# A change to a kernel

A Trainium2 kernel in raw Bass. Each change is traced through the code before it is run; then its result is given, and at the end why.

## The inputs

From the reference program:

~~~python
kernel_name = 'mk_flamingo_gated_d2_seqx_r2_7758e7'
~~~

The reference program's inputs, by name, type and shape:

~~~text
x: float32 [2, 2048, 512]
ctx_1024: float32 [2, 154, 512]
mask_BxS2_ik0: int32 [2, 154]
g_xattn: float32 [2]
g_ffn: float32 [2]
L0_xattn_Wq: float32 [512, 512]
L0_xattn_bq: float32 [512]
L0_xattn_Wk: float32 [512, 512]
L0_xattn_bk: float32 [512]
L0_xattn_Wv: float32 [512, 512]
L0_xattn_bv: float32 [512]
L0_xattn_Wo: float32 [512, 512]
L0_xattn_bo: float32 [512]
L0_ffn_W: float32 [8, 512, 512]
L0_ffn_b: float32 [8, 512]
L0_ffn_logits: float32 [8]
L0_ffn_u: float32 [8]
L1_xattn_Wq: float32 [512, 512]
L1_xattn_bq: float32 [512]
L1_xattn_Wk: float32 [512, 512]
L1_xattn_bk: float32 [512]
L1_xattn_Wv: float32 [512, 512]
L1_xattn_bv: float32 [512]
L1_xattn_Wo: float32 [512, 512]
L1_xattn_bo: float32 [512]
L1_ffn_w1: float32 [2048, 512]
L1_ffn_b1: float32 [2048]
L1_ffn_w2: float32 [512, 2048]
L1_ffn_b2: float32 [512]
~~~

## The kernel

This version passes the check below. Parts that the changes do not touch are left out, as marked.

~~~python
from contextlib import ExitStack
import numpy as np
import concourse.bass as bass
from concourse import mybir
FP32 = mybir.dt.float32
FP32R = mybir.dt.float32r
BF16 = mybir.dt.bfloat16
I32 = mybir.dt.int32
U32 = mybir.dt.uint32
ALU = mybir.AluOpType
ACT = mybir.ActivationFunctionType
AX = mybir.AxisListType
P = 128
B, S, D = 2, 2048, 512
KEYS = 154
HEADS = 16
HD = D // HEADS
F = 2048
OPS = 8
LAYERS = 2
CH = D // P
HPG = P // HD
TOK = 512
SUB = TOK // P
TILES = B * S // P
STEPS_B = S // TOK
STEPS = B * STEPS_B
# ... lines 28 to 30 left out
FC = F // P
# ... lines 32 to 35 left out
Q_EPS = 1e-8
MAGIC = 12582912.0
CREDIT = 1
# ... lines 39 to 42 left out
DRAIN = {16: [("Q", 2)], 17: [("Q", 3)], 19: [("PV", 3)], 20: [("WO", 0)], 21: [("WO", 1)], 22: [("WO", 2)],
         23: [("WO", 3)]}
OF_BEFORE = (("Q", 2), ("Q", 3), ("PV", 3), ("WO", 0), ("WO", 1), ("WO", 2), ("WO", 3))
OF_NEXT = (("XT", 0), ("XT", 1), ("XT", 2), ("XT", 3), ("Q", 0), ("Q", 1))
def select(table, leave_out):
    events, uses, his = {}, 0, 0
    for k in sorted(table):
        events[k] = []
        for kind, i in table[k]:
            if (kind, i) not in leave_out:
                events[k].append((kind, i, uses, his))
                uses, his = uses + 1, his + (kind != "WO")
    return events, uses, his
EVENTS = {"first": select(WINDOW, OF_BEFORE),
          "full": select(WINDOW, ()),
          "last": select(WINDOW, OF_NEXT),
          "drain": select(DRAIN, ()),
          "end": select(DRAIN, (("Q", 2), ("Q", 3)))}
CARRIED = ("PV", 2, -1, -1)
KV_USES, KV_HIS = CH + 2, CH
PROLOGUE = 2 * CH
FULL_USES, FULL_HIS = EVENTS["full"][1:]
DENSE = [("OUT", 0), ("XT", 0), ("XT", 1), ("OUT", 1), ("XT", 2), ("XT", 3), ("OUT", 2), ("OUT", 3)]
# ... lines 66 to 72 stand in the diff
            return ctx.enter_context(nc.sbuf_tensor(name, shape, dt))
        def sem(name):
            return ctx.enter_context(nc.semaphore(name))
        wa_hi = sb("wa_hi", [P, CH, D], FP32R)
        wa_lo = sb("wa_lo", [P, CH, D], FP32R)
        wo_hi = sb("wo_hi", [P, CH, D], FP32R)
        wo_lo = sb("wo_lo", [P, CH, D], FP32R)
        k_hi = sb("k_hi", [P, CH, HPG * KEYS], FP32R)
        k_lo = sb("k_lo", [P, CH, HPG * KEYS], FP32R)
        v_main = sb("v_main", [P, D], FP32)
        v_rem = sb("v_rem", [P, CH, P], FP32)
        xt_hi = sb("xt_hi", [P, CH, TOK], FP32R)
        xt_lo = sb("xt_lo", [P, CH, TOK], FP32R)
        ot_hi = sb("ot_hi", [P, CH, TOK], FP32R)
        ot_lo = sb("ot_lo", [P, CH, TOK], FP32R)
        q_hi = sb("q_hi", [P, CH, TOK], FP32R)
        q_lo = sb("q_lo", [P, CH, TOK], FP32R)
        xn = sb("xn", [P, SUB, D], FP32)
# ... lines 91 to 93 left out
        pT = sb("pT", [P, HPG + 1, TOK], FP32)
# ... lines 95 to 100 left out
        stats = sb("stats", [P, SUB, 6], FP32)
        meanvar = sb("meanvar", [P, SUB, 2], FP32)
        vareps = sb("vareps", [P, SUB], FP32)
        rstd = sb("rstd", [P, SUB], FP32)
# ... lines 105 to 113 left out
        ps = ctx.enter_context(nc.psum_tensor("ps", [P, 8, 512], FP32))
        consts = sem("consts")
        zeroed = sem("zeroed")
        small_in = sem("small_in")
# ... lines 118 to 134 left out
        a_free = sem("a_free")
# ... lines 136 to 162 left out
        def tile_of(n):
            return flat(X[:, bass.ds(n, 1), :])
# ... lines 165 to 189 left out
        def layer_program(eng, l, kv, prologue, units):
            def one(kind, b, step):
# ... lines 192 to 208 left out
        def schedule(kind):
            events = EVENTS[kind][0]
            draining = kind in ("drain", "end")
# ... lines 212 to 219 left out
        def _(sp):
# ... lines 221 to 251 left out
            idx = sp.value_load(gidx[0:1, 0:1], min_val=0, max_val=OPS - 1)
# ... lines 253 to 263 left out
        def _(pool):
# ... lines 265 to 293 left out
            def units(l, b, step, a, h, kind, a_static):
                ks, draining, carried, _ = schedule(kind)
# ... lines 296 to 318 left out
        def _(act):
# ... lines 320 to 345 left out
            def exps(l, unit0, k, carried):
                act.wait_ge(pn_done, unit0 + ((k - 1 if carried else max(k - 1, 0)) + CREDIT))
                for h in range(HPG):
                    if l == 0:
                        if h == 0:
                            act.wait_ge(max_done, unit0 + (k + 1))
                        src = sc[:, k % 2, h, :]
                    else:
                        if h % 2 == 0:
                            act.wait_ge(max_done, unit0 * 2 + (2 * k + h // 2 + 1 - STEPS * UNITS))
                        src = score_bank(2 * k + h // 2)[:, (h % 2) * KEYS:(h % 2 + 1) * KEYS]
# ... lines 357 to 369 left out
            def event(l, kind, i, bank, use):
                if kind == "XT":
                    upper(use, bank, xt_hi[:, i, :])
                elif kind == "Q":
                    upper(use, bank, q_hi[:, i, :], bias_cols[:, 3 * l, i:i + 1])
                elif kind == "PV":
                    upper(use, bank, ot_hi[:, i, :], bias_cols[:, 3 * l + 2, i:i + 1])
            def kv(l, b):
                a0, _ = at["kv", l, b]
                for g in range(CH):
                    act.wait_ge(a_full, a0 + g + 1)
                    act.activation(k_tmp[:, g, :], work(a0 + g)[:, 0:KEYS], ACT.Identity, scale=SCALE,
                                   bias=bk_scaled[:, l, g:g + 1]).then_inc(k_tmp_done, 1)
# ... lines 383 to 394 left out
            def units(l, b, step, a, h, kind, a_static):
                unit0 = (step + l * STEPS) * UNITS
                ks, draining, carried, events_of = schedule(kind)
# ... lines 398 to 422 left out
        def _(dve):
# ... lines 424 to 450 left out
            def lower_of_weights(n, done, pairs):
                dve.wait_ge(raw_in, n)
                for j, (dst, src, hi) in enumerate(pairs):
                    dve.wait_ge(split_hi, done + j + 1)
                    dve.tensor_tensor(dst, src, hi.bitcast(FP32), ALU.subtract).then_inc(split_lo, 1)
            def statistics(n, which):
                for s in which:
                    dve.bn_stats(stats[:, s, :], tile_of(n + s)).then_inc(stats_done, 1)
            def aggregates(ln):
                dve.wait_ge(stats_done, (ln + 1) * SUB)
                dve.memset(vareps[:, :], LN_EPS)
                for s in range(SUB):
                    dve.bn_aggr(meanvar[:, s, :], stats[:, s, :]).then_inc(aggr_done, 1)
            def normalised(ln, n, which):
                for s in which:
                    if s == 0:
                        dve.wait_ge(rstd_done, ln + 1)
                    dve.tensor_scalar(xn[:, s, :], tile_of(n + s), meanvar[:, s, 0:1], rstd[:, s:s + 1],
                                      ALU.subtract, ALU.mult).then_inc(xn_ready, 1)
# ... lines 470 to 473 left out
            def lower(hi_count, bank, dst, hi, bias=None):
                dve.wait_ge(hi_done, hi_count)
                if bias is None:
                    dve.tensor_tensor(dst, bank, hi.bitcast(FP32), ALU.subtract).then_inc(a_free, 1)
                else:
                    dve.scalar_tensor_tensor(out=dst, in0=bank, scalar=bias, in1=hi.bitcast(FP32),
                                             op0=ALU.add, op1=ALU.subtract).then_inc(a_free, 1)
            def residual(use, bank, n, gate_col, pre):
                dve.wait_ge(a_full, use + 1)
                dve.wait_ge(pre_added, pre)
                dve.scalar_tensor_tensor(out=tile_of(n), in0=bank, scalar=gate[:, gate_col:gate_col + 1],
                                         in1=tile_of(n), op0=ALU.mult, op1=ALU.add).then_inc(a_free, 1)
            def maxima(l, b, unit0, k):
                for half in range(2):
                    v = 2 * k + half
                    dve.wait_ge(s_full, unit0 * 2 + (v + 1))
                    bank = score_bank(v).rearrange("p (h k) -> p h k", h=2)
# ... lines 491 to 496 left out
                if l == 0:
                    dve.wait_ge(s_free, unit0 * 2 + (2 * k + 2 + CREDIT))
# ... lines 499 to 505 left out
                    dve.tensor_scalar(nmax[:, k % 2, :], smax[:, k % 2, :], -1.0, None, ALU.mult).then_inc(max_done, 1)
            def reciprocals(l, unit0, k):
                if l == 0:
                    dve.wait_ge(exp_done, unit0 + (k + 1))
                else:
                    dve.wait_ge(s_free, unit0 * 2 + (2 * k + 2 + CREDIT))
                dve.reciprocal(rec[:, k % 2, :], rsum[:, k % 2, :]).then_inc(rec_done, 1)
            def copy_pT(unit0, k):
                g, s = k // SUB, k % SUB
                dve.wait_ge(t_full, unit0 + (k + 1 + CREDIT))
# ... lines 516 to 519 left out
            def event(l, kind, i, bank, use, hi_count, step):
                if kind == "XT":
                    lower(hi_count, work(bank), xt_lo[:, i, :], xt_hi[:, i, :])
                elif kind == "Q":
                    lower(hi_count, work(bank), q_lo[:, i, :], q_hi[:, i, :], bias_cols[:, 3 * l, i:i + 1])
                elif kind == "PV":
                    lower(hi_count, work(bank), ot_lo[:, i, :], ot_hi[:, i, :], bias_cols[:, 3 * l + 2, i:i + 1])
                else:
                    residual(use, work(bank), step * SUB + (i - SUB), 2 * l, step * SUB + ((LN[l] - 1) * SUB + i + 1))
            def kv(l, b):
                a0, h0 = at["kv", l, b]
                for g in range(CH):
# ... lines 532 to 536 left out
                    i.then_inc(a_free, 1)
                dve.wait_ge(a_full, a0 + CH + 1)
                dve.tensor_copy(v_main[:, :], work(a0 + CH)).then_inc(a_free, 1)
# ... lines 540 to 544 left out
                i.then_inc(a_free, 1)
            def prologue(l):
# ... lines 547 to 553 left out
                for i in range(PROLOGUE):
                    event(l, "XT" if i < CH else "Q", i % CH, a0 + i, a0 + i, h0 + i + 1, 0)
            def units(l, b, step, a, h, kind, a_static):
                unit0 = (step + l * STEPS) * UNITS
                ks, draining, carried, events_of = schedule(kind)
                ln, n_next = step + (LN[l] + 1), (step + 1) * SUB
                for k in ks:
                    if not draining:
                        maxima(l, b, unit0, k)
# ... lines 563 to 569 stand in the diff
                        if k < 2:
                            statistics(n_next, (2 * k, 2 * k + 1))
                        if k == 1:
                            aggregates(ln)
                        if k in (2, 3):
                            normalised(ln, n_next, (2 * k - 4, 2 * k - 3))
                if (l, kind, b) == (0, "first", 0):
                    dve.wait_ge(x_in1, 16)
            layer_program(dve, 0, kv, prologue, units)
            dve.wait_ge(a_free, at["dense start"][0])
# ... lines 580 to 587 left out
            def dense_step(step, a, h, j, turned, norm):
                hi = 0
                for n, (kind, i) in enumerate(DENSE if turned else [e for e in DENSE if e[0] == "OUT"]):
# ... lines 591 to 615 left out
        def _(pe):
            pe.sem_inc(t_full, CREDIT)
            pe.wait_ge(consts, 4)
            def three_passes(out, pairs):
                n = 3 * len(pairs)
                j = 0
                for (w_hi, w_lo), (m_hi, m_lo) in pairs:
                    for w, m in ((w_hi, m_hi), (w_hi, m_lo), (w_lo, m_hi)):
                        last = nc.tensor.matmul(out, w, m, start=(j == 0), stop=(j == n - 1))
                        j += 1
                return last
            def transposes(bank, c, ln):
                for s in range(SUB):
                    if c == 0 and s == 0:
                        pe.wait_ge(xn_ready, (ln + 1) * SUB)
                    last = nc.tensor.transpose(work(bank)[:, s * P:(s + 1) * P], xn[:, s, c * P:(c + 1) * P], ident[:, :])
                last.then_inc(a_full, 1)
# ... lines 633 to 640 left out
            def values(bank, g):
                nc.tensor.matmul(work(bank), v_rem[:, g, :], pT[:, HPG, :], start=True, stop=False, skip_group_check=True)
                for h in range(HPG):
                    last = nc.tensor.matmul(work(bank)[h * HD:(h + 1) * HD, :],
                                            v_main[:, (g * HPG + h) * HD:(g * HPG + h + 1) * HD], pT[:, h, :],
                                            start=False, stop=(h == HPG - 1), skip_group_check=True)
                last.then_inc(a_full, 1)
            def kv(l, b):
                a0, _ = at["kv", l, b]
                pe.wait_ge(raw_in, (48, 128, 192, 272)[l * B + b])
                for g in range(CH):
                    if a0 + g >= 2:
                        pe.wait_ge(a_free, a0 + g - 1)
                    for c in range(CH):
                        last = nc.tensor.matmul(work(a0 + g)[:, 0:KEYS], raw_a[:, c, g * P:(g + 1) * P],
                                                ctx_t[:, c, :], start=(c == 0), stop=(c == CH - 1))
                    last.then_inc(a_full, 1)
                pe.wait_ge(a_free, a0 + CH - 1)
                for c in range(CH):
                    last = nc.tensor.matmul(work(a0 + CH), ctx_t[:, c, 0:P], raw_b[:, c, :],
                                            start=(c == 0), stop=(c == CH - 1))
                last.then_inc(a_full, 1)
                pe.wait_ge(a_free, a0 + CH)
                for h in range(HPG):
                    for c in range(CH):
                        last = nc.tensor.matmul(
# ... lines 667 to 669 left out
                last.then_inc(a_full, 1)
            def prologue(l):
                a0, _ = at["prologue", l]
                for c in range(CH):
                    pe.wait_ge(a_free, a0 + c - 1)
                    transposes(c, c, LN[l])
                pe.wait_ge(a_free, a0 + CH)
                pe.wait_ge(split_lo, 3 * l + 1)
                for m in range(CH):
                    pe.wait_ge(a_free, a0 + CH + max(m - 1, 0))
                    queries(m, m)
            def units(l, b, step, a, h, kind, a_static):
                unit0 = (step + l * STEPS) * UNITS
                group0 = (step + l * STEPS) * CH
                ks, draining, carried, events_of = schedule(kind)
                if (kind, b) == ("first", 0):
                    pe.wait_ge(split_lo, 3 * l + 2)
                for k in ks:
                    if not draining:
                        g, s = k // SUB, k % SUB
                        q = slice(s * P, (s + 1) * P)
                        if k == 0:
                            pe.wait_ge(a_free, a - 2 if carried else a)
                        for half in range(2):
                            v = 2 * k + half
                            pe.wait_ge(s_free, unit0 * 2 + ((v - 3 if carried else max(v - 3, 0)) + CREDIT))
# ... lines 696 to 698 left out
                    for name, i, use, _ in events_of(k):
                        pe.wait_ge(a_free, a + (use if (name, i) == ("WO", 0) else use - 1))
                        bank = a_static + use
# ... lines 702 to 707 left out
                        else:
                            back = 1 if i == CH - 1 and not draining else 0
                            pe.wait_ge(ptm_out, unit0 + ((i + 1) * SUB - back * UNITS + CREDIT))
                            pe.wait_ge(ptr_out, group0 + (i + 1 - back * CH + CREDIT))
                            values(bank, i)
                    t = k - LAG_T
                    if (carried or t >= 0) and t < UNITS:
                        pe.wait_ge(pn_done, unit0 + (t + 1 + CREDIT))
                        pe.wait_ge(ptm_out, unit0 + (t + CREDIT))
                        s = t % SUB
                        if s == 0:
                            pe.wait_ge(ptr_out, group0 + (t // SUB + CREDIT))
                        nc.tensor.transpose(PTR[:, s * P:(s + 1) * P], pn_rem[:, t % 2, :], ident[:, :])
                        for h in range(HPG):
                            i = nc.tensor.transpose(PTM[:, h * P:(h + 1) * P], pn_main[:, t % 2, h, :], ident[:, :])
# ... lines 723 to 725 left out
            for c in range(CH):
                pe.wait_ge(a_free, a0 + c - 1)
# ... lines 728 to 730 left out
            def dense_step(step, a, j, turned):
                for n, (kind, i) in enumerate(DENSE if turned else [e for e in DENSE if e[0] == "OUT"]):
                    pe.wait_ge(a_free, a + (0 if n == 0 else n - 1))
# ... lines 734 to 736 left out
                        out_rows(n, i, hi_bufs[j], lo_bufs[j], wa_hi, wa_lo)
            a0, _ = at["dense"]
            with pe.Fori(0, (STEPS - 2) // 2) as it:
                for j in range(2):
                    dense_step(it * 2 + j, it * (2 * DENSE_USES) + (a0 + j * DENSE_USES), j, True)
            kv(1, 0)
            a0, _ = at["dense end"]
# ... lines 744 to 752 stand in the diff
            return ctx.enter_context(nc.sbuf_tensor(name, shape, dt))
        def sem(name):
            return ctx.enter_context(nc.semaphore(name))
        xq_t = sb("xq_t", [P, CH, B * S], BF16)
        w1_t = sb("w1_t", [P, CH, F], BF16)
        w2_t = sb("w2_t", [P, FC, D], BF16)
        raw = sb("raw", [P, FC, D], FP32)
        h_relu = sb("h_relu", [P, HB, TOK], FP32)
        rounded = sb("rounded", [P, 2, D], BF16)
        diag = sb("diag", [P, P], FP32)
# ... lines 763 to 776 stand in the diff
        col = sb("col", [P, 12, FC], FP32)
        one = sb("one", [P, 16], FP32)
        b1_c = sb("b1_c", [P, FC], FP32)
        b2_r = sb("b2_r", [P, D], FP32)
        s2_r = sb("s2_r", [P, D], FP32)
        row_tmp = sb("row_tmp", [P, 3, D], FP32)
        gate_raw = sb("gate_raw2", [P, 4], FP32)
        gate = sb("gate2", [P, 4], FP32)
        ps = ctx.enter_context(nc.psum_tensor("ps2", [P, 8, 512], FP32))
        consts = sem("q_consts")
        w1_in = sem("q_w1_in")
        w2_in = sem("q_w2_in")
# ... lines 789 to 798 stand in the diff
        aggr_done = sem("q_aggr")
        rstd_done = sem("q_rstd")
# ... lines 801 to 810 stand in the diff
        rows_done = sem("q_rows")
        h_full = sem("q_hf")
        h_relued = sem("q_hr")
        h_rounded = sem("q_hi")
        o_full = sem("q_of")
        o_scaled = sem("q_os")
        o_done = sem("q_od")
        pre_added = sem("q_pre")
# ... lines 819 to 837 stand in the diff
                sp.dma_start(ov[:, bass.ds(it * SUB, SUB), :], X[:, bass.ds(it * SUB, SUB), :]).then_inc(stored, 16)
            sp.wait_ge(stored, 16 * STEPS)
        @block.gpsimd
        def _(pool):
            pool.memset(ones[:, :], 1.0).then_inc(consts, 1)
            pool.memset(magic[:, :], MAGIC).then_inc(consts, 1)
            pool.memset(neg_half[:, :], -0.5).then_inc(consts, 1)
            pool.tensor_copy(ident_b[:, :], ident[:, :]).then_inc(consts, 1)
            pool.wait_ge(consts, 3)
            pool.wait_ge(aggr_done, 1)
            pool.tensor_scalar(vareps[:, :], meanvar[:, :, 1], LN_EPS, None, ALU.add).then_inc(rstd_done, 1)
            pool.wait_ge(rstd_done, 1)
            pool.tensor_tensor(rstd[:, :], vareps[:, :], neg_half[:, :], ALU.pow).then_inc(rstd_done, 1)
            pool.wait_ge(rows_done, 2)
            with pool.Fori(0, TILES) as n:
                pool.tensor_tensor(tile_of(n), tile_of(n), b2_r[:, :], ALU.add).then_inc(pre_added, 1)
# ... lines 854 to 890 stand in the diff
                    act.wait_ge(h_full, it * FC + (f + 1))
                    act.wait_ge(h_rounded, it * FC + (max(f + 1 - HB, 0) + CREDIT))
                    act.activation(h_relu[:, f % HB, :], ps[:, f % HB, :], ACT.Relu, scale=col[:, 8, f:f + 1],
                                   bias=col[:, 9, f:f + 1]).then_inc(h_relued, 1)
        @block.vector
        def _(dve):
            steps = [0]
            def step(i):
                steps[0] += 1
                i.then_inc(vec, 1)
                dve.wait_ge(vec, steps[0])
            def magic_round(dst, v, tmp, keep):
                step(dve.tensor_scalar(tmp, v, MAGIC, -MAGIC, ALU.add, ALU.add))
                step(dve.tensor_tensor(keep, v, v, ALU.mult))
                step(dve.tensor_scalar(keep, keep, 2.0**44, None, ALU.is_lt))
# ... lines 906 to 977 stand in the diff
            step(dve.tensor_scalar(col[:, 5, :], col[:, 5, :], 0.0, None, ALU.max))
            step(dve.tensor_reduce(one[:, 2:3], col[:, 5, :], axis=AX.X, op=ALU.max))
            maximum_of_partitions(1)
            step(dve.tensor_scalar(one[:, 6:7], one[:, 3:4], Q_EPS, 1.0 / 255.0, ALU.max, ALU.mult))
            step(dve.reciprocal(one[:, 7:8], one[:, 6:7]))
            step(dve.tensor_scalar(col[:, 8, :], sc1, one[:, 7:8], None, ALU.mult))
            dve.tensor_scalar(col[:, 9, :], bq1, one[:, 7:8], None, ALU.mult).then_inc(h_scaled, 1)
            dve.wait_ge(gate_done, 1)
            v2, t2, k2 = (row_tmp[:, j, :] for j in range(3))
            step(dve.tensor_scalar(s2_r[:, :], s2_r[:, :], one[:, 6:7], None, ALU.mult))
            step(dve.reciprocal(v2, s2_r[:, :]))
            step(dve.tensor_tensor(v2, v2, b2_r[:, :], ALU.mult))
            magic_round(v2, v2, t2, k2)
            step(dve.tensor_tensor(v2, v2, s2_r[:, :], ALU.mult))
            dve.tensor_scalar(b2_r[:, :], v2, gate[:, 3:4], None, ALU.mult).then_inc(rows_done, 1)
            dve.tensor_scalar(s2_r[:, :], s2_r[:, :], gate[:, 3:4], None, ALU.mult).then_inc(rows_done, 1)
            dve.wait_ge(rows_done, 2)
            with dve.Fori(0, STEPS) as it:
                for f in range(FC):
                    dve.wait_ge(h_relued, it * FC + (f + 1 + CREDIT))
                    if f == 0:
                        dve.wait_ge(o_full, it * SUB + CREDIT)
                    dve.tensor_scalar(h_q[:, f, :], h_relu[:, f % HB, :], MAGIC, -MAGIC, ALU.add, ALU.add).then_inc(h_rounded, 1)
                for s in range(SUB):
                    dve.wait_ge(o_full, it * SUB + (s + 1 + CREDIT))
                    dve.wait_ge(pre_added, it * SUB + (s + 1))
                    if s >= 2:
                        dve.wait_ge(o_done, it * SUB + (s - 1))
                    dve.tensor_tensor(row_tmp[:, s % 2, :], ps[:, 4 + s % 2, :], s2_r[:, :], ALU.mult).then_inc(o_scaled, 1)
                    dve.wait_ge(o_scaled, it * SUB + (s + 1 + CREDIT))
                    n = it * SUB + s
                    dve.tensor_tensor(tile_of(n), tile_of(n), row_tmp[:, s % 2, :], ALU.add).then_inc(o_done, 1)
        @block.tensor
# ... lines 1011 to 1055 stand in the diff
                    pe.wait_ge(h_relued, it * FC + (max(f + 1 - HB, 0) + CREDIT))
                    h_chunk(f % HB, it, f).then_inc(h_full, 1)
                for s in range(SUB):
                    pe.wait_ge(o_scaled, it * SUB + (max(s - 1, 0) + CREDIT))
                    for f in range(FC):
                        if s == 0:
                            pe.wait_ge(h_rounded, it * FC + (f + 1 + CREDIT))
                        last = nc.tensor.matmul(ps[:, 4 + s % 2, :], h_q[:, f, s * P:(s + 1) * P], w2_t[:, f, :],
                                                start=(f == 0), stop=(f == FC - 1))
                    last.then_inc(o_full, 1)
def flamingo(nc, x, ctxT, mask, gates, cols, rows, weights, W0, logits, u, w1, b1_cols, w2, b2_row, out):
    ctx = ExitStack()
    with ctx:
        def sb(name, shape, dt):
            return ctx.enter_context(nc.sbuf_tensor(name, shape, dt))
        def sem(name):
# ... lines 1072 to 1079 stand in the diff
    nc = bacc.Bacc("TRN2", target_bir_lowering=False, num_devices=1)
    arrays = {}
    def give(name, a):
        a = np.ascontiguousarray(a)
        arrays[name] = a
        return nc.dram_tensor(name, a.shape, mybir.dt.from_np(a.dtype), kind="ExternalInput").ap()
    i = {k: np.asarray(v) for k, v in inputs.items()}
    def columns(name, a):
        return give(name, a.reshape(-1, P).T)
    x = give("x_in", i["x"].reshape(B * S, D))
    ctxT = give("ctx_T", i["ctx_1024"].reshape(B * KEYS, D).T)
    mask = give("mask_in", i["mask_BxS2_ik0"].reshape(B * KEYS))
    gates = give("gates", np.stack([i["g_xattn"], i["g_ffn"]], axis=1).reshape(4))
    cols, rows, weights = [], [], []
    for l in range(LAYERS):
        pre = f"L{l}_xattn_"
        cols.append([columns(f"b{n}{l}", i[pre + "b" + n]) for n in "qkv"])
        rows.append(give(f"bo{l}", i[pre + "bo"]))
        weights.append([give(f"W{n}T{l}", i[pre + "W" + n].T) for n in "qkvo"])
    rows.append(give("b0_in", i["L0_ffn_b"]))
    W0 = give("W0", i["L0_ffn_W"])
    logits = give("logits", i["L0_ffn_logits"].reshape(1, OPS))
    u = give("u", i["L0_ffn_u"].reshape(1, OPS))
    w1, w2 = give("w1", i["L1_ffn_w1"]), give("w2", i["L1_ffn_w2"])
    b1_cols, b2_row = columns("b1_in", i["L1_ffn_b1"]), give("b2_in", i["L1_ffn_b2"])
# ... lines 1105 to 1108 left out
~~~

## The check

Each version is built for the chip and then run in the instruction-level simulator with its race detector on. The run must end, and the outputs must be finite and agree with the reference within bounds. A version can fail by a data race, a semaphore race, a deadlock, NaN or inf, wrong values, a read of memory that it has not written, or a refusal by the build. The simulator fills memory that was never written with NaN and refuses most reads of bytes that still belong to an earlier tile.

## Change 1, to the kernel above

~~~diff
--- before.py
+++ after.py
@@ -66,7 +66,7 @@
 DENSE_USES = len(DENSE)
 def flat(ap):
     return ap.rearrange("p a n -> p (a n)")
-def attention_layers(nc, x, ctxT, mask, gates, cols, rows, weights, W0, logits, u, X, ident):
+def attention_layers(nc, x, ctxT, mask, gates, cols, rows, weights, W0, logits, u, X, ident, x_stats, row_max):
     ctx = ExitStack()
     with ctx:
         def sb(name, shape, dt):
@@ -563,7 +563,13 @@
                     if (carried or k >= 1) and k - 1 < UNITS:
                         reciprocals(l, unit0, k - 1)
                     for name, i, use, hi in events_of(k - 1):
-                        event(l, name, i, a_static + use, a + use, h + (hi + 1), step + 1 if draining else step)
+                        of = step + 1 if draining else step
+                        event(l, name, i, a_static + use, a + use, h + (hi + 1), of)
+                        if (l, name) == (1, "WO"):
+                            n = of * SUB + (i - SUB)
+                            dve.wait_ge(a_free, a + (use + 1))
+                            dve.tensor_reduce(row_max[:, bass.ds(n, 1)], tile_of(n), axis=AX.X, op=ALU.max)
+                            dve.bn_stats(flat(x_stats[:, bass.ds(n, 1), :]), tile_of(n))
                     if l == 1 and (carried or k >= LAG_T) and k - LAG_T < UNITS:
                         copy_pT(unit0, k - LAG_T)
                     if kind in ("first", "full"):
@@ -744,9 +750,21 @@
             dense_step(STEPS - 2, a0, 0, True)
             dense_step(STEPS - 1, a0 + DENSE_USES, 1, False)
             layer_program(pe, 1, kv, prologue, units)
-def quantised_ffn(nc, w1, b1_cols, w2, b2_row, gates, out, X, ident):
-    PIECES = 2 * FC
+def quantised_ffn(nc, w1, b1_cols, w2, b2_row, gates, out, X, ident, x_stats, row_max):
     HB = 4
+    PAIRS = FC // 2
+    PAIR_BANKS = (0, 1, 2, 0, 1, 2, 0, 1)
+    PAIR_CREDIT = 3
+    FIRST_JOBS = [("x", i) for i in range(SUB)] + [("w1", i) for i in range(SUB)]
+    rest = [("w1", i) for i in range(SUB, FC)] + [("x", i) for i in range(SUB)]
+    STEP0 = [rest[2 * i:2 * i + 2] for i in range(PAIRS)]
+    LOOP = [[[("x", 0)], [("x", 1)], [("w2", 2 * j)], [], [("x", 2)], [("x", 3)], [("w2", 2 * j + 1)], []]
+            for j in range(2)]
+    LAST = [[], [("w2", 0)], [], [("w2", 1)], [], [("w2", 2)], [("w2", 3)], []]
+    JOBS0 = len(FIRST_JOBS) + len(rest)
+    LOOP_JOBS = sum(len(jobs) for steps in LOOP for jobs in steps)
+    LOOPS = (STEPS - 2) // 2
+    JOBS = JOBS0 + LOOPS * LOOP_JOBS + CH
     ctx = ExitStack()
     with ctx:
         def sb(name, shape, dt):
@@ -763,14 +781,15 @@
         ones = sb("ones", [P, P], FP32)
         ident_b = sb("ident_b", [P, P], BF16)
         magic = sb("magic", [P, 1], FP32)
-        s_w = sb("s_w", [P, 2, FC], FP32)
-        r_w = sb("r_w", [P, 2, FC], FP32)
-        stats = sb("stats2", [P, TILES, 6], FP32)
+        s_w1 = sb("s_w1", [P, FC], FP32)
+        r_w1 = sb("r_w1", [P, FC], FP32)
+        s_w2 = sb("s_w2", [P, 1], FP32)
+        r_w2 = sb("r_w2", [P, 1], FP32)
         meanvar = sb("meanvar2", [P, TILES, 2], FP32)
         vareps = sb("vareps2", [P, TILES], FP32)
         rstd = sb("rstd2", [P, TILES], FP32)
         neg_half = sb("neg_half2", [P, TILES], FP32)
-        row_max = sb("row_max", [P, TILES], FP32)
+        norm_max = sb("norm_max", [P, TILES], FP32)
         x_bias = sb("x_bias", [P, TILES], FP32)
         x_scale = sb("x_scale", [P, TILES], FP32)
         h_max = sb("h_max", [P, STEPS, FC], FP32)
@@ -789,10 +808,10 @@
         small_in = sem("q_small")
         vec = sem("q_vec")
         w_scaled = sem("q_ws")
-        w_magic = sem("q_wm")
-        w_rounded = sem("q_wr")
-        w_turned = sem("q_wt")
-        w_out = sem("q_wo")
+        scaled = sem("q_js")
+        rounded_done = sem("q_jr")
+        turned = sem("q_jt")
+        turned_out = sem("q_jo")
         gate_done = sem("q_gate")
         diag_done = sem("q_diag")
         srow_full = sem("q_srow")
@@ -801,10 +820,8 @@
         part_max = sem("q_pmax")
         global_max = sem("q_gmax")
         x_scaled = sem("q_xs")
-        x_relu = sem("q_xr")
-        x_rounded = sem("q_xi")
-        x_turned = sem("q_xt")
-        x_out = sem("q_xo")
+        w2_vec = sem("q_w2v")
+        s2_done = sem("q_s2")
         m_full = sem("q_mf")
         m_free = sem("q_mr")
         h_scaled = sem("q_hs")
@@ -819,19 +836,48 @@
         stored = sem("q_st")
         block = ctx.enter_context(nc.Block())
         h_q = raw[:, 0:FC // 2, :].rearrange("p f d -> p (f d)").bitcast(BF16).rearrange("p (f n) -> p f n", f=FC)
-        def psum_bf16(bank):
-            return ps[:, bank, 0:TOK // 2].bitcast(BF16)
+        def turned_bank(j):
+            return ps[:, 6 + j % 2, 0:TOK // 2].bitcast(BF16)
+        def pair_banks(i):
+            return 2 * PAIR_BANKS[i]
+        def pairs_before(i):
+            return max(k for k in range(-PAIRS, i) if PAIR_BANKS[k % PAIRS] == PAIR_BANKS[i]) + 1
+        def first_pass(eng, before, start_step, pair, job, middle=lambda: None):
+            def step_of(step, c, j0, j0_static, pairs, new_chunk):
+                start_step(step, c if new_chunk else None)
+                n = 0
+                for i in range(PAIRS):
+                    n_before = n
+                    n += len(pairs[i])
+                    jobs = [(j0 + k, j0_static + k, kind, step + 1, idx, c)
+                            for k, (kind, idx) in enumerate(pairs[i], n_before)]
+                    pair(step, i, lambda: [job(*a) for a in jobs])
+            for k, (kind, idx) in enumerate(FIRST_JOBS):
+                before(k)
+                job(k, k, kind, 0, idx, None)
+            before(len(FIRST_JOBS))
+            step_of(0, None, len(FIRST_JOBS), len(FIRST_JOBS), STEP0, False)
+            middle()
+            per_step = LOOP_JOBS // 2
+            with eng.Fori(0, LOOPS) as it:
+                for j in range(2):
+                    step_of(it * 2 + (j + 1), it, it * LOOP_JOBS + (JOBS0 + j * per_step), JOBS0 + j * per_step,
+                            LOOP[j], j == 0)
+            last = JOBS0 + LOOPS * LOOP_JOBS
+            step_of(STEPS - 1, LOOPS, last, last, LAST, True)
         def tile_of(n):
             return flat(X[:, bass.ds(n, 1), :])
         @block.sync
         def _(sp):
-            sp.dma_start(raw[:, :, :], w1.rearrange("(f p) d -> p f d", p=P)).then_inc(w1_in, 16)
+            w1_v, w2_v = w1.rearrange("(f p) d -> p f d", p=P), w2.rearrange("(c p) (r d) -> c p r d", p=P, d=D)
+            for c in range(CH):
+                sp.dma_start(raw[:, 4 * c:4 * c + 4, :], w1_v[:, 4 * c:4 * c + 4, :]).then_inc(w1_in, 16)
             sp.dma_start(b1_c[:, :], b1_cols).then_inc(small_in, 16)
             sp.dma_start(b2_r[:, :], b2_row.partition_broadcast(P)).then_inc(small_in, 16)
             sp.dma_start(gate_raw[:, :], gates.partition_broadcast(P)).then_inc(small_in, 16)
-            sp.wait_ge(w_magic, FC)
-            sp.dma_start(raw[:, :, :].rearrange("p (c r) d -> p c (r d)", c=CH),
-                         w2.rearrange("(c p) f -> p c f", p=P)).then_inc(w2_in, 16)
+            for c in range(CH):
+                sp.wait_ge(scaled, SUB + 4 * c + 4)
+                sp.dma_start(raw[:, 4 * c:4 * c + 4, :], w2_v[c]).then_inc(w2_in, 16)
             ov = out.rearrange("(t p) n -> p t n", p=P)
             with sp.Fori(0, STEPS) as it:
                 sp.wait_ge(o_done, it * SUB + SUB)
@@ -854,37 +900,48 @@
         @block.scalar
         def _(act):
             act.sem_inc(h_relued, CREDIT)
+            act.wait_ge(consts, 4)
+            def copy_out(j, j_static, kind, step, i, c):
+                act.wait_ge(turned, j + 1)
+                src = turned_bank(j_static).rearrange("p (i q) -> p i q", i=4)
+                if kind == "x":
+                    dst = xq_t[:, :, bass.ds((step * SUB + i) * P, P)]
+                elif kind == "w1":
+                    dst = w1_t[:, :, i * P:(i + 1) * P]
+                else:
+                    dst = w2_t[:, 4 * i:4 * i + 4, bass.ds(c * P, P)]
+                act.activation(dst, src, ACT.Copy).then_inc(turned_out, 1)
+            def scale_job(j, j_static, kind, step, i, c):
+                if j_static >= 2:
+                    act.wait_ge(rounded_done, j - 1)
+                dst = h_relu[:, j_static % 2, :]
+                if kind == "x":
+                    if j_static == 0:
+                        act.wait_ge(x_scaled, 1)
+                    n = step * SUB + i
+                    a = act.activation(dst, tile_of(n), ACT.Relu, scale=x_scale[:, bass.ds(n, 1)],
+                                       bias=x_bias[:, bass.ds(n, 1)])
+                elif kind == "w1":
+                    act.wait_ge(w_scaled, i // 4 + 1)
+                    a = act.activation(dst, raw[:, i, :], ACT.Identity, scale=r_w1[:, i:i + 1], bias=magic[:, :])
+                else:
+                    act.wait_ge(w_scaled, CH + 1 + c)
+                    a = act.activation(dst, flat(raw[:, bass.ds(c * 4 + i, 1), :]), ACT.Identity, scale=r_w2[:, :],
+                                       bias=magic[:, :])
+                a.then_inc(scaled, 1)
+            held = []
+            def job(*a):
+                scale_job(*a)
+                if held:
+                    copy_out(*held.pop())
+                held.append(a)
+            def flush():
+                if held:
+                    copy_out(*held.pop())
+            first_pass(act, lambda k: None, lambda step, c: None,
+                       lambda step, i, jobs: (jobs(), flush() if i == PAIRS - 1 else None), job)
             act.wait_ge(small_in, 48)
             act.activation(gate[:, :], gate_raw[:, :], ACT.Tanh).then_inc(gate_done, 1)
-            act.wait_ge(consts, 4)
-            def copy_piece(p):
-                act.wait_ge(w_turned, p + 1)
-                src = psum_bf16(p % 2).rearrange("p (i q) -> p i q", i=4)
-                if p < FC:
-                    dst = w1_t[:, :, p * P:(p + 1) * P]
-                else:
-                    c, r = (p - FC) // 4, (p - FC) % 4
-                    dst = w2_t[:, 4 * r:4 * r + 4, c * P:(c + 1) * P]
-                act.activation(dst, src, ACT.Copy).then_inc(w_out, 1)
-            for p in range(PIECES):
-                if p % FC == 0:
-                    act.wait_ge(w_scaled, p // FC + 1)
-                c = p if p < FC else (p - FC) // 4
-                if p >= 2:
-                    act.wait_ge(w_rounded, p - 1)
-                act.activation(h_relu[:, p % 2, :], raw[:, p % FC, :], ACT.Identity, scale=r_w[:, p // FC, c:c + 1],
-                               bias=magic[:, :]).then_inc(w_magic, 1)
-                if p >= 2:
-                    copy_piece(p - 2)
-            copy_piece(PIECES - 2)
-            copy_piece(PIECES - 1)
-            act.wait_ge(x_scaled, 1)
-            act.wait_ge(w_rounded, PIECES)
-            for n in range(TILES):
-                if n >= 2:
-                    act.wait_ge(x_rounded, n - 1)
-                act.activation(h_relu[:, n % 2, :], X[:, n, :], ACT.Relu, scale=x_scale[:, n:n + 1],
-                               bias=x_bias[:, n:n + 1]).then_inc(x_relu, 1)
             act.wait_ge(h_scaled, 1)
             with act.Fori(0, STEPS) as it:
                 for f in range(FC):
@@ -906,72 +963,84 @@
                 step(dve.tensor_tensor(tmp, tmp, v, ALU.subtract))
                 step(dve.tensor_tensor(tmp, tmp, keep, ALU.mult))
                 step(dve.tensor_tensor(dst, v, tmp, ALU.add))
-            for buffers_free in (h_rounded, m_free, o_scaled):
+            for buffers_free in (h_rounded, o_scaled, s2_done):
                 dve.sem_inc(buffers_free, CREDIT)
+            dve.sem_inc(m_free, PAIR_CREDIT)
             for n in range(TILES):
-                dve.bn_stats(stats[:, n, :], X[:, n, :])
-            step(dve.tensor_reduce(row_max[:, :], X[:, :, :], axis=AX.X, op=ALU.max))
-            for n in range(TILES):
-                i = dve.bn_aggr(meanvar[:, n, :], stats[:, n, :])
+                i = dve.bn_aggr(meanvar[:, n, :], x_stats[:, n, :])
             i.then_inc(aggr_done, 1)
-            for j, arrived in enumerate((w1_in, w2_in)):
-                n = FC if j == 0 else CH
-                dve.wait_ge(arrived, 16)
-                src = raw[:, :, :] if j == 0 else raw[:, :, :].rearrange("p (c r) d -> p c (r d)", c=CH)
-                step(dve.tensor_reduce(s_w[:, j, 0:n], src, axis=AX.X, op=ALU.max, apply_absolute_value=True))
-                step(dve.tensor_scalar(s_w[:, j, 0:n], s_w[:, j, 0:n], Q_EPS, 1.0 / 127.0, ALU.max, ALU.mult))
-                dve.reciprocal(r_w[:, j, 0:n], s_w[:, j, 0:n]).then_inc(w_scaled, 1)
-                for p in range(j * FC, (j + 1) * FC):
-                    dve.wait_ge(w_magic, p + 1)
-                    if p >= 2:
-                        dve.wait_ge(w_turned, p - 1)
-                    dve.tensor_scalar(rounded[:, p % 2, :], h_relu[:, p % 2, :], -MAGIC, None, ALU.add).then_inc(w_rounded, 1)
+            def scales_of_w1(c):
+                dve.wait_ge(w1_in, 16 * (c + 1))
+                s, r = s_w1[:, 4 * c:4 * c + 4], r_w1[:, 4 * c:4 * c + 4]
+                step(dve.tensor_reduce(s, raw[:, 4 * c:4 * c + 4, :], axis=AX.X, op=ALU.max, apply_absolute_value=True))
+                step(dve.tensor_scalar(s, s, Q_EPS, 1.0 / 127.0, ALU.max, ALU.mult))
+                dve.reciprocal(r, s).then_inc(w_scaled, 1)
+            def scales_of_w2(c):
+                dve.wait_ge(w2_in, c * 16 + 16)
+                dve.tensor_reduce(s_w2[:, :], raw[:, bass.ds(c * 4, 4), :], axis=AX.XY, op=ALU.max,
+                                  apply_absolute_value=True).then_inc(w2_vec, 1)
+                dve.wait_ge(w2_vec, c * 2 + 1)
+                dve.tensor_scalar(s_w2[:, :], s_w2[:, :], Q_EPS, 1.0 / 127.0, ALU.max, ALU.mult).then_inc(w2_vec, 1)
+                dve.wait_ge(w2_vec, c * 2 + 2)
+                dve.reciprocal(r_w2[:, :], s_w2[:, :]).then_inc(w_scaled, 1)
+                dve.tensor_scalar(diag[:, :], ident[:, :], s_w2[:, :], None, ALU.mult).then_inc(diag_done, 1)
             def maximum_of_partitions(j):
                 dve.tensor_scalar(diag[:, :], ident[:, :], one[:, 2 * j:2 * j + 1], None, ALU.mult).then_inc(part_max, 1)
                 dve.wait_ge(global_max, j + 1)
-                step(dve.tensor_reduce(one[:, 2 * j + 1:2 * j + 2], ps[:, 6, 0:P], axis=AX.X, op=ALU.max))
+                step(dve.tensor_reduce(one[:, 2 * j + 1:2 * j + 2], ps[:, 6, P:2 * P], axis=AX.X, op=ALU.max))
             dve.wait_ge(rstd_done, 2)
-            step(dve.tensor_tensor(row_max[:, :], row_max[:, :], meanvar[:, :, 0], ALU.subtract))
-            step(dve.tensor_tensor(row_max[:, :], row_max[:, :], rstd[:, :], ALU.mult))
-            step(dve.tensor_reduce(one[:, 0:1], row_max[:, :], axis=AX.X, op=ALU.max))
+            step(dve.tensor_tensor(norm_max[:, :], row_max[:, :], meanvar[:, :, 0], ALU.subtract))
+            step(dve.tensor_tensor(norm_max[:, :], norm_max[:, :], rstd[:, :], ALU.mult))
+            step(dve.tensor_reduce(one[:, 0:1], norm_max[:, :], axis=AX.X, op=ALU.max))
             maximum_of_partitions(0)
             step(dve.tensor_scalar(one[:, 4:5], one[:, 1:2], Q_EPS, 1.0 / 255.0, ALU.max, ALU.mult))
             step(dve.reciprocal(one[:, 5:6], one[:, 4:5]))
             step(dve.tensor_scalar(x_scale[:, :], rstd[:, :], one[:, 5:6], None, ALU.mult))
             step(dve.tensor_scalar(x_bias[:, :], meanvar[:, :, 0], -1.0, None, ALU.mult))
             dve.tensor_tensor(x_bias[:, :], x_bias[:, :], x_scale[:, :], ALU.mult).then_inc(x_scaled, 1)
-            for c in range(CH):
-                if c:
-                    dve.wait_ge(srow_full, c)
-                dve.tensor_scalar(diag[:, :], ident[:, :], s_w[:, 1, c:c + 1], None, ALU.mult).then_inc(diag_done, 1)
-            dve.wait_ge(srow_full, CH)
-            dve.tensor_copy(s2_r[:, :], ps[:, 7, :]).then_inc(vec, 1)
-            steps[0] += 1
-            def copy_x(n):
-                dve.wait_ge(x_turned, n + 1)
-                dve.tensor_copy(xq_t[:, :, n * P:(n + 1) * P],
-                                psum_bf16(2 + n % 2).rearrange("p (i q) -> p i q", i=4)).then_inc(x_out, 1)
-            for n in range(TILES):
-                dve.wait_ge(x_relu, n + 1)
-                if n >= 2:
-                    dve.wait_ge(x_turned, n - 1)
-                dve.tensor_scalar(rounded[:, n % 2, :], h_relu[:, n % 2, :], MAGIC, -MAGIC, ALU.add, ALU.add).then_inc(x_rounded, 1)
-                if n >= 1:
-                    copy_x(n - 1)
-            copy_x(TILES - 1)
+            def job(j, j_static, kind, step_of_x, i, c):
+                dve.wait_ge(scaled, j + 1)
+                if j_static >= 2:
+                    dve.wait_ge(turned, j - 1)
+                if kind == "x":
+                    a = dve.tensor_scalar(rounded[:, j_static % 2, :], h_relu[:, j_static % 2, :], MAGIC, -MAGIC,
+                                          ALU.add, ALU.add)
+                else:
+                    a = dve.tensor_scalar(rounded[:, j_static % 2, :], h_relu[:, j_static % 2, :], -MAGIC, None, ALU.add)
+                a.then_inc(rounded_done, 1)
+            scales_before = {SUB: 0, 2 * SUB: 1}
+            scales_at_pair = {1: 2, 3: 3}
+            chunk = [None]
+            def before(k):
+                if k in scales_before:
+                    scales_of_w1(scales_before[k])
+            def start_step(step_now, c):
+                chunk[0] = c
+                if c is not None:
+                    scales_of_w2(c)
+            def pair(step_now, i, jobs):
+                if isinstance(step_now, int) and step_now == 0 and i in scales_at_pair:
+                    scales_of_w1(scales_at_pair[i])
+                jobs()
+                dve.wait_ge(m_full, step_now * PAIRS + (i + 1))
+                b = pair_banks(i)
+                dve.tensor_reduce(flat(h_max[:, bass.ds(step_now, 1), 2 * i:2 * i + 2]), ps[:, b:b + 2, :], axis=AX.X,
+                                  op=ALU.max).then_inc(m_free, 1)
+                if chunk[0] is not None and i == 4:
+                    c = chunk[0]
+                    dve.wait_ge(srow_full, c + 1)
+                    dve.tensor_copy(s2_r[:, bass.ds(c * P, P)], ps[:, 6, 0:P]).then_inc(s2_done, 1)
             sc1, bq1, v1, t1, k1 = (col[:, j, :] for j in range(5))
-            dve.wait_ge(small_in, 48)
-            step(dve.tensor_scalar(sc1, s_w[:, 0, :], one[:, 4:5], None, ALU.mult))
-            step(dve.reciprocal(v1, sc1))
-            step(dve.tensor_tensor(v1, v1, b1_c[:, :], ALU.mult))
-            magic_round(bq1, v1, t1, k1)
-            step(dve.tensor_tensor(bq1, bq1, sc1, ALU.mult))
-            with dve.Fori(0, STEPS) as it:
-                for f in range(0, FC, 2):
-                    dve.wait_ge(m_full, it * (FC // 2) + (f // 2 + 1))
-                    dve.tensor_reduce(flat(h_max[:, bass.ds(it, 1), f:f + 2]), ps[:, f % 8:f % 8 + 2, :], axis=AX.X,
-                                      op=ALU.max).then_inc(m_free, 1)
-            dve.wait_ge(m_free, STEPS * FC // 2 + CREDIT)
+            def scale_and_bias_of_h():
+                dve.wait_ge(small_in, 48)
+                step(dve.tensor_scalar(sc1, s_w1[:, :], one[:, 4:5], None, ALU.mult))
+                step(dve.reciprocal(v1, sc1))
+                step(dve.tensor_tensor(v1, v1, b1_c[:, :], ALU.mult))
+                magic_round(bq1, v1, t1, k1)
+                step(dve.tensor_tensor(bq1, bq1, sc1, ALU.mult))
+            first_pass(dve, before, start_step, pair, job, scale_and_bias_of_h)
+            dve.wait_ge(s2_done, CH + CREDIT)
+            dve.wait_ge(m_free, STEPS * PAIRS + PAIR_CREDIT)
             step(dve.tensor_reduce(col[:, 5, :], h_max[:, :, :].rearrange("p s f -> p f s"), axis=AX.X, op=ALU.max))
             step(dve.tensor_tensor(col[:, 5, :], col[:, 5, :], sc1, ALU.mult))
             step(dve.tensor_tensor(col[:, 5, :], col[:, 5, :], bq1, ALU.add))
@@ -1011,45 +1080,49 @@
         def _(pe):
             pe.sem_inc(o_full, CREDIT)
             pe.wait_ge(consts, 4)
-            for p in range(PIECES):
-                pe.wait_ge(w_rounded, p + 1)
-                if p >= 2:
-                    pe.wait_ge(w_out, p - 1)
-                for i in range(4):
-                    last = nc.tensor.transpose(psum_bf16(p % 2)[:, i * P:(i + 1) * P], rounded[:, p % 2, i * P:(i + 1) * P],
-                                               ident_b[:, :])
-                last.then_inc(w_turned, 1)
             def spread_maxima(j):
                 pe.wait_ge(part_max, j + 1)
-                nc.tensor.matmul(ps[:, 6, 0:P], ones[:, :], diag[:, :], start=True, stop=True).then_inc(global_max, 1)
+                nc.tensor.matmul(ps[:, 6, P:2 * P], ones[:, :], diag[:, :], start=True, stop=True).then_inc(global_max, 1)
             spread_maxima(0)
-            for c in range(CH):
-                pe.wait_ge(diag_done, c + 1)
-                nc.tensor.matmul(ps[:, 7, c * P:(c + 1) * P], ones[:, :], diag[:, :], start=True, stop=True)\
-                    .then_inc(srow_full, 1)
-            for n in range(TILES):
-                pe.wait_ge(x_rounded, n + 1)
-                if n >= 2:
-                    pe.wait_ge(x_out, n - 1)
-                for i in range(4):
-                    last = nc.tensor.transpose(psum_bf16(2 + n % 2)[:, i * P:(i + 1) * P],
-                                               rounded[:, n % 2, i * P:(i + 1) * P], ident_b[:, :])
-                last.then_inc(x_turned, 1)
+            last_even = [None]
+            def job(j, j_static, kind, step, i, c):
+                if j_static % 2 == 0:
+                    last_even[0] = j
+                pe.wait_ge(rounded_done, j + 1)
+                if j_static >= 2:
+                    pe.wait_ge(turned_out, j - 1)
+                for q in range(4):
+                    last = nc.tensor.transpose(turned_bank(j_static)[:, q * P:(q + 1) * P],
+                                               rounded[:, j_static % 2, q * P:(q + 1) * P], ident_b[:, :])
+                last.then_inc(turned, 1)
             def h_chunk(bank, it, f):
                 for c in range(CH):
                     last = nc.tensor.matmul(ps[:, bank, :], w1_t[:, c, f * P:(f + 1) * P],
                                             xq_t[:, c, bass.ds(it * TOK, TOK)], start=(c == 0), stop=(c == CH - 1))
                 return last
-            pe.wait_ge(x_out, TILES)
-            pe.wait_ge(w_out, PIECES)
-            with pe.Fori(0, STEPS) as it:
-                for f in range(FC):
-                    if f % 2 == 0:
-                        pe.wait_ge(m_free, it * (FC // 2) + (max(f // 2 - 3, 0) + CREDIT))
-                    last = h_chunk(f % 8, it, f)
-                    if f % 2:
-                        last.then_inc(m_full, 1)
-            pe.wait_ge(m_free, STEPS * FC // 2 + CREDIT)
+            chunk = [None]
+            def start_step(step, c):
+                chunk[0] = c
+            def pair(step, i, jobs):
+                first = isinstance(step, int) and step == 0
+                if first:
+                    pe.wait_ge(turned_out, SUB + 2 * i + 2)
+                elif i == 0:
+                    pe.wait_ge(turned_out, (step - 1) * (LOOP_JOBS // 2) + JOBS0)
+                pe.wait_ge(m_free, step * PAIRS + (pairs_before(i) + PAIR_CREDIT))
+                b = pair_banks(i)
+                h_chunk(b, step, 2 * i)
+                h_chunk(b + 1, step, 2 * i + 1).then_inc(m_full, 1)
+                if chunk[0] is not None and i == 5:
+                    pe.wait_ge(s2_done, chunk[0] + (1 + CREDIT))
+                jobs()
+                if chunk[0] is not None and i == 3:
+                    pe.wait_ge(turned_out, last_even[0] + 1)
+                    pe.wait_ge(diag_done, chunk[0] + 1)
+                    nc.tensor.matmul(ps[:, 6, 0:P], ones[:, :], diag[:, :], start=True, stop=True).then_inc(srow_full, 1)
+            first_pass(pe, lambda k: None, start_step, pair, job)
+            pe.wait_ge(turned_out, JOBS)
+            pe.wait_ge(m_free, STEPS * PAIRS + PAIR_CREDIT)
             spread_maxima(1)
             with pe.Fori(0, STEPS) as it:
                 for f in range(FC):
@@ -1072,8 +1145,10 @@
             return ctx.enter_context(nc.semaphore(name))
         X = sb("X", [P, TILES, D], FP32)
         ident = sb("ident", [P, P], FP32)
-        attention_layers(nc, x, ctxT, mask, gates, cols, rows, weights, W0, logits, u, X, ident)
-        quantised_ffn(nc, w1, b1_cols, w2, b2_row, gates, out, X, ident)
+        x_stats = sb("x_stats", [P, TILES, 6], FP32)
+        row_max = sb("row_max", [P, TILES], FP32)
+        attention_layers(nc, x, ctxT, mask, gates, cols, rows, weights, W0, logits, u, X, ident, x_stats, row_max)
+        quantised_ffn(nc, w1, b1_cols, w2, b2_row, gates, out, X, ident, x_stats, row_max)
 def kernel(**inputs):
     import concourse.bacc as bacc
     from concourse.bass_utils import run_bass_kernel_spmd
~~~

### Trace

1. The hunks in order.
 - `attention_layers` gains `x_stats` and `row_max`.
 - Layer 1 "WO" events gain a wait on `a_free`, a `tensor_reduce` into `row_max[:, n]` and a `bn_stats` into `x_stats[:, n, :]`.
 - `quantised_ffn` gets job tables, per-chunk scales, `norm_max`, and new semaphores `scaled`, `rounded_done`, `turned`, `turned_out`, `w2_vec`, `s2_done`.
 - Sync loads w1 in four DMAs on `w1_in`, and w2 in four on `w2_in`.
 - Scalar, vector and tensor blocks interleave quantise-and-turn jobs with the first matmul pass. Turn banks are 6 and 7, pair banks 0..5, and bank 6 also holds the maxima and the scale row.
 - `flamingo` allocates `x_stats` and `row_max`.

2. WO statistics. `residual` increments `a_free` to `a + use + 1` and the next line waits `a + (use + 1)`. The passing `pe.wait_ge(a_free, a + use - 1)` uses the same absolute numbering, so this wait covers the residual when every earlier increment is also DVE's. `lower`, `residual` and `kv` on DVE all increment it in order. For the last layer n is `of * SUB + (i - SUB)`, the argument that `residual` receives through `step * SUB + (i - SUB)`. In "first", WO is left out through `OF_BEFORE`; in "drain", `step + 1` gives the last step. With `i - SUB`, full at step s covers tiles of step s-1. All 32 tiles are written. When step is an int, `bass.ds(n, 1)` is still valid, as `tile_of` uses it.

3. Does the DVE FFN read `x_stats` safely? `bn_aggr(meanvar[:, n, :], x_stats[:, n, :])` runs in the second block, after the first `nc.Block()`. The passing version likewise reads X there with no semaphore on the residuals, so a block end orders engines. The removed full-X statistics leave `row_max` as first-block data. Readers and writers are on the same engine across that boundary. Closed.

4. Sync. `w1_in` gets four DMAs; DVE waits 16, 32, 48, 64 for chunks 0..3. Do different increments meet these waits? The Trainium skill's DMA page warns that two DMAs in flight sharing one semaphore can let a wait at 16·(k+1) pass before DMA k has landed, because a later DMA's engine completions fill the count. Here four DMAs start back to back with no wait between, on one semaphore, and `dve.wait_ge(w1_in, 16 * (c + 1))` for c = 0 is reached while all four may be in flight. Sixteen increments can be any mix, so chunk 0 need not be landed. Does any line order them? Between the `sp.dma_start(raw[:, 4 * c:4 * c + 4, :]...)` calls there is none. The DVE reaches the wait after aggregates, `rstd_done` and several steps, so in time w1 has probably landed, but nothing orders it.

5. Same for `small_in`: three DMAs, waited only at the total 48, so it is sound. For `w2_in`: DMA c is issued after `scaled >= SUB + 4*c + 4`, and DVE waits `c*16 + 16`. The w1 jobs run 4..7 then, after FIRST_JOBS (8 jobs: x0..3, w1 0..3), w1 4..15. `scaled` reaches 8 after w1 0..3, 12 after 4..7, 16 and 20. So four w2 DMAs are issued at different points of step 0, each while the former may be in flight. The DVE's first `w2_in` wait is at the start of step 1, with value 16, when DMAs 0..3 may all be outstanding. The intermediate values 16, 32, 48 share the defect.

6. Does the passing code wait on partial counts in the same way? `raw_in` has `(48, 128, 192, 272)` and its issue order is left out. The `stored` semaphore is only waited at its total. The sync output loop is unaltered. No printed line shows an accepted partial wait with several DMAs in flight.

7. Scalar jobs. `scale_job` j writes `h_relu[:, j % 2]` after `rounded_done >= j - 1`, i.e. DVE finished job j-2. JOBS0 is 8 + 16 = 24, `LOOP_JOBS` is 12, 6 per step, so parity holds: 24 + 6 = 30. LAST has 4 jobs and starts at 24 + 3·12 = 60; STEPS = 8, LOOPS = 3, JOBS = 64. That equals 32 x + 16 w1 + 16 w2. x jobs: 4 + 4 + 6·4 = 32, with kind step `step + 1`; for step 6 x is 7. Correct. w2: chunk c in loop `it` uses j=0 indices 0, 1 and j=1 indices 2, 3; LAST uses chunk 3.

8. Held copies. ACT's copy of j waits `turned >= j+1`, after issuing scale of j+1, which needs `rounded_done >= j`. DVE round of j needs `scaled >= j+1` and `turned >= j-1`. PE turn of j needs `turned_out >= j-1`. At step ends `flush` empties. FIRST_JOBS leave w1 3 held, flushed in step 0. PE at step 0 pair 0 waits `turned_out >= 4 + 0 + 2 = 6`: x0..3 plus w1 0, 1, and ACT has copied six after scale 7. Pair 7 wants 20, w1 15; job 19 is copied when job 20 is scaled. rest pairs: pair 6 holds x0, x1 (jobs 20, 21), so it is issued on ACT before pair 7. Progress holds.

9. Deadlock by PE program order: pair 3 in a chunk step waits `turned_out >= last_even + 1`. In LOOP j=0, jobs by pair are x0, x1, w2, none, x2...; last even job is 24+2 = 26, the w2 at pair 2. Its copy happens on ACT after scale of job 27, at pair 4 (x2). Scale 27 needs `rounded_done >= 26`, i.e. jobs up to 25: met. So copy 26 proceeds without PE's pair 4. In LAST, w2 jobs 60, 61, 62, 63 at pairs 1, 3, 5, 6; at pair 3 after job 61, last even is 60, copied after scale 61. Good. The chunk condition holds only in j = 0 steps and LAST. `diag` is rewritten by the next `scales_of_w2` after `srow_full >= c+1` was waited: ordered.

10. Bank 6 as row: PE writes it after even turn copied; DVE reads at pair 4 after `srow_full`; next even turn after pair 5's `s2_done >= c + 2`. At pair 4 of the j=0 step the x2 job is number 27, odd, bank 7; x3 is 28 at pair 5 after the wait. LAST: pair 5 job 62 even, waited. DVE at pair 4 rounds job 27 first, needing `turned >= 26`, fine. `s2_r[:, c*P]` covers 512 columns.

11. Pair banks. `pairs_before(0)`: bank 0 in previous cycle at pair 6, k = -2, giving -1; with credit 3 at step 0 the wait is 2, met. pair 3: last at 0, 1+3 = 4. `m_free` correct. w2 raw reuse: chunk c rows overwritten after `scaled` says ACT finished, but DVE's `scales_of_w1(c)` read precedes `w_scaled`, which ACT waited. `scales_of_w1(2)` at pair 1, needed by w1 8 at rest index 4, pair 2: fine. w1 12 is at pair 4, scales at pair 3: fine. `s_w2`/`r_w2` rewriting: DVE's chunk c+1 reduce follows rounds of all chunk c jobs, so ACT has read. The same-engine pair `tensor_scalar` diag reading `s_w2` is ordered by `w2_vec`.

12. First activations: `x_scaled` at j 0; `magic` via consts 4. The later h pass needs `h_relu` free; ACT's scale of pass two follows `h_scaled`. `h_q` overlays raw rows 0..7 after all w2 scaling, known through `scaled` on DVE. Space grows by small items: `x_stats` 768 bytes, replacing `stats`.

13. The remaining fault is the intermediate waits on one DMA semaphore, 16, 32 and 48 of `w1_in` with four DMAs outstanding, and the same on `w2_in`. It is independent of arrival timing, since a race detector looks at which increments can meet a wait. All four DMAs are issued from one queue, but the Trainium skill denies FIFO completion. The data arithmetic, banks and progress close. The forecast is a semaphore race at `w1_in`, with some chance that the detector treats same-queue increments as ordered.

Verdict before the run: it fails with a semaphore race (chance of passing: 42 in 100).

### Result

The version failed with a semaphore race.

~~~text
SemaphoreRace: DVE (I-12983) waits for semaphore $134 q_w1_in >= 16, which can be met by SP (I-12309) (incremented it to 16) and also by SP (I-12312) (incremented it to 64): on hardware the wait may pass after either.
~~~

## Trying a fix

Step 4 found it: the DVE wait for 16 on `q_w1_in` ($134) can be fed by SP's DMA that brings it to 64. Step 5 names the same slip on `w2_in`. Static chunks can take separate semaphores; the looped `w2_in` wait needs its DMAs ordered.

~~~diff
--- before.py
+++ after.py
@@ -804,5 +804,5 @@
         ps = ctx.enter_context(nc.psum_tensor("ps2", [P, 8, 512], FP32))
         consts = sem("q_consts")
-        w1_in = sem("q_w1_in")
+        w1_in = [sem(f"q_w1_in{c}") for c in range(CH)]
         w2_in = sem("q_w2_in")
         small_in = sem("q_small")
@@ -872,5 +872,5 @@
             w1_v, w2_v = w1.rearrange("(f p) d -> p f d", p=P), w2.rearrange("(c p) (r d) -> c p r d", p=P, d=D)
             for c in range(CH):
-                sp.dma_start(raw[:, 4 * c:4 * c + 4, :], w1_v[:, 4 * c:4 * c + 4, :]).then_inc(w1_in, 16)
+                sp.dma_start(raw[:, 4 * c:4 * c + 4, :], w1_v[:, 4 * c:4 * c + 4, :]).then_inc(w1_in[c], 16)
             sp.dma_start(b1_c[:, :], b1_cols).then_inc(small_in, 16)
             sp.dma_start(b2_r[:, :], b2_row.partition_broadcast(P)).then_inc(small_in, 16)
@@ -878,4 +878,6 @@
             for c in range(CH):
                 sp.wait_ge(scaled, SUB + 4 * c + 4)
+                if c:
+                    sp.wait_ge(w2_in, 16 * c)
                 sp.dma_start(raw[:, 4 * c:4 * c + 4, :], w2_v[c]).then_inc(w2_in, 16)
             ov = out.rearrange("(t p) n -> p t n", p=P)
@@ -971,5 +973,5 @@
             i.then_inc(aggr_done, 1)
             def scales_of_w1(c):
-                dve.wait_ge(w1_in, 16 * (c + 1))
+                dve.wait_ge(w1_in[c], 16)
                 s, r = s_w1[:, 4 * c:4 * c + 4], r_w1[:, 4 * c:4 * c + 4]
                 step(dve.tensor_reduce(s, raw[:, 4 * c:4 * c + 4, :], axis=AX.X, op=ALU.max, apply_absolute_value=True))
~~~

Each w1 semaphore now has one DMA, so its 16 has one source. Each w2 DMA is issued after the earlier ones have landed, so later increments come after those that a DVE wait counted. The new SP waits depend only on DMAs already issued and close no cycle. Three more semaphores are needed, while the change drops more old ones than it adds. A fault later in the interleaved pass, not reached before, is the main risk. Chance of passing: 82 in 100.

The patched version passed the check.

The run confirms that the patched version passes in the simulator; it was not run on a chip. The patch cures the fault: each full count on `w1_in[c]` belongs to one load. The four w1 loads can still overlap; the w2 loads give up any overlap with one another. No run reported a race on `w2_in` or tested either hunk alone, so the need for the w2 hunk rests on the code.

## Why change 1 failed

The deciding rule is on the Trainium skill's DMA page: the engines that carry one DMA finish independently, so early completions of a later DMA can fill an intermediate count on a shared semaphore. Before the change one w1 load fed the wait for 16, and one w2 load its own; those full counts protected these lines.

A chip could be harmed: the page reports stale reads in one trn2 test program with this pattern. Here the reduction could read unlanded bytes and give wrong scales (not run).

The trace in hindsight. The forecast was right, by the real cause; step 4 decided it. One slip: step 5 says "four w2 DMAs are issued at different points of step 0"; the first waits for `scaled` 8, reached by job 7, the last of `FIRST_JOBS`, before step 0. Its `w2_in` finding stands by the same rule, and the patched version has a wait for it. The failing run settles step 13's doubt: the detector does not take same-queue increments as ordered. Step 2's single-engine claim for `a_free`, its claim that all 32 tiles are written, and step 6's `raw_in` rest partly on left-out lines; step 3's block-end ordering is inferred. The patched version's pass agrees with these but does not prove them one by one.

To carry over. When several DMAs share one semaphore, check for every wait below the final total that each increment it does not count is ordered after the wait, or after the increments that it counts.
